# Feed-forward output bias moved to GpSimd; final residual sum and output store done in groups of four tiles

A Trainium2 kernel in raw Bass, reviewed for correctness before it was run.

## The reference

~~~python
import numpy as np
import jax
import jax.numpy as jnp
def _softmax(x, axis=-1):
    return jax.nn.softmax(x, axis=axis)
def _gelu(x):
    return jax.nn.gelu(x, approximate=True)
def _silu(x):
    return jax.nn.silu(x)
def _sigmoid(x):
    return jax.nn.sigmoid(x)
def _layernorm(x, axis=-1, eps=1e-05):
    m = jnp.mean(x, axis=axis, keepdims=True)
    v = jnp.var(x, axis=axis, keepdims=True)
    return (x - m) / jnp.sqrt(v + eps)
def _scatter_add(tgt, idx, src, axis=0):
    return tgt.at[idx].add(src)
def _segment_sum(src, seg, n):
    return jax.ops.segment_sum(src, seg, n)
kernel_name = 'mk_prb_d1_jaxref_r8_6dbaef'
def setup_inputs(seed: int=0):
    np.random.seed(seed)
    _w = jnp.asarray
    def _L0_attn_setup():
        import jax, jax.numpy as jnp
        import numpy as np
        B, S, E, H = (4, 128, 128, 16)
        D = E // H
        NEG_INF = -1000000000.0
        def _xavier(key, shape, fan_in, fan_out):
            a = (6.0 / (fan_in + fan_out)) ** 0.5
            return jax.random.uniform(key, shape, jnp.float32, -a, a)
        key = jax.random.key(seed)
        kx, kq, kk, kv, ko = jax.random.split(key, 5)
        x = jax.random.normal(kx, (B, S, E), jnp.float32)
        Wq = _xavier(kq, (H, D, D), D, D)
        Wk = _xavier(kk, (H, D, D), D, D)
        Wv = _xavier(kv, (H, D, D), D, D)
        W_O = _xavier(ko, (E, E), E, E)
        return {'x': x, 'Wq': Wq, 'Wk': Wk, 'Wv': Wv, 'W_O': W_O}
    _L0_attn_in = _L0_attn_setup()
    def _L0_ffn_setup():
        import jax, jax.numpy as jnp
        import numpy as np
        DIM = 128
        DEPTH = 6
        HEADS = 16
        DIM_HEAD = 64
        WINDOW = 32
        INNER = HEADS * DIM_HEAD
        DIM_INNER = int(DIM * 4 * 2 / 3)
        QK_SCALE = 8.0
        def shift_tokens(t):
            a, s = jnp.split(t, 2, -1)
            s = jnp.pad(s, ((0, 0), (1, 0), (0, 0)))[:, :-1]
            return jnp.concatenate([a, s], -1)
        def l2norm(t):
            return t / jnp.maximum(jnp.linalg.norm(t, axis=-1, keepdims=True), 1e-12)
        def rotate_half(x):
            x1, x2 = jnp.split(x, 2, -1)
            return jnp.concatenate([-x2, x1], -1)
        def rotary_tables(n):
            half = jnp.arange(0, DIM_HEAD, 2, dtype=jnp.float32)
            inv_freq = 1.0 / 10000.0 ** (half / DIM_HEAD)
            t = jnp.arange(n, dtype=jnp.float32)
            freqs = t[:, None] * inv_freq[None, :]
            freqs = jnp.concatenate([freqs, freqs], -1)
            base_scale = (half + 0.4 * DIM_HEAD) / (1.4 * DIM_HEAD)
            power = (t - n // 2) / (WINDOW // 2)
            scale = base_scale[None, :] ** power[:, None]
            scale = jnp.concatenate([scale, scale], -1)
            return (freqs, scale)
        def local_attention(q, k, v):
            b, h, n, d = q.shape
            w = WINDOW
            nw = n // w
            bq = q.reshape(b, h, nw, w, d)
            bk = k.reshape(b, h, nw, w, d)
            bv = v.reshape(b, h, nw, w, d)
            def look(t):
                p = jnp.pad(t, ((0, 0), (0, 0), (1, 0), (0, 0), (0, 0)))
                return jnp.concatenate([p[:, :, :nw], p[:, :, 1:]], axis=3)
            bk2, bv2 = (look(bk), look(bv))
            seq = jnp.arange(n).reshape(nw, w)
            seq_p = jnp.pad(seq, ((1, 0), (0, 0)), constant_values=-1)
            jt = jnp.concatenate([seq_p[:nw], seq_p[1:]], axis=1)
            it = seq[:, :, None]
            jb = jt[:, None, :]
            mask = (it < jb) | (it > jb + w) | (jb == -1)
            sim = jnp.einsum('bhwie,bhwje->bhwij', bq, bk2) * QK_SCALE
            sim = jnp.where(mask, -jnp.finfo(sim.dtype).max, sim)
            attn = jax.nn.softmax(sim, -1)
            out = jnp.einsum('bhwij,bhwje->bhwie', attn, bv2)
            return out.reshape(b, h, n, d)
        def attn_layer(x, Wqkv, qs, ksc, Wo):
            b, n, _ = x.shape
            qkv = x @ Wqkv
            q, k, v = jnp.split(qkv, 3, -1)
            sh = lambda t: t.reshape(b, n, HEADS, DIM_HEAD).transpose(0, 2, 1, 3)
            q, k, v = (sh(q), sh(k), sh(v))
            q = l2norm(q) * qs
            k = l2norm(k) * ksc
            freqs, scale = rotary_tables(n)
            cos, sin = (jnp.cos(freqs), jnp.sin(freqs))
            q = q * cos * scale + rotate_half(q) * sin * scale
            inv = 1.0 / scale
            k = k * cos * inv + rotate_half(k) * sin * inv
            out = local_attention(q, k, v)
            out = out.transpose(0, 2, 1, 3).reshape(b, n, INNER)
            return out @ Wo
        def ffn_layer(x, g, bln, W1, b1, W2, b2):
            mu = x.mean(-1, keepdims=True)
            var = ((x - mu) ** 2).mean(-1, keepdims=True)
            xn = (x - mu) / jnp.sqrt(var + 1e-05) * g + bln
            hg = xn @ W1 + b1
            a, gate = jnp.split(hg, 2, -1)
            return a * jax.nn.gelu(gate, approximate=False) @ W2 + b2
        key = jax.random.key(seed)
        ks = jax.random.split(key, 8)
        B, N = (2, 256)
        init = lambda k, shape: jax.random.normal(k, shape, jnp.float32) * 0.02
        return {'x': jax.random.normal(ks[0], (B, N, DIM), jnp.float32), 'Wqkv': init(ks[1], (DEPTH, DIM, 3 * INNER)), 'q_scale': jnp.ones((DEPTH, DIM_HEAD), jnp.float32), 'k_scale': jnp.ones((DEPTH, DIM_HEAD), jnp.float32), 'Wo': init(ks[2], (DEPTH, INNER, DIM)), 'ln_g': jnp.ones((DEPTH, DIM), jnp.float32), 'ln_b': jnp.zeros((DEPTH, DIM), jnp.float32), 'W1': init(ks[3], (DEPTH, DIM, 2 * DIM_INNER)), 'b1': jnp.zeros((DEPTH, 2 * DIM_INNER), jnp.float32), 'W2': init(ks[4], (DEPTH, DIM_INNER, DIM)), 'b2': jnp.zeros((DEPTH, DIM), jnp.float32)}
    _L0_ffn_in = _L0_ffn_setup()
    _d = {'L0_attn_x': _L0_attn_in['x'], 'L0_attn_Wq': _L0_attn_in['Wq'], 'L0_attn_Wk': _L0_attn_in['Wk'], 'L0_attn_Wv': _L0_attn_in['Wv'], 'L0_attn_W_O': _L0_attn_in['W_O'], 'L0_ffn_Wqkv': _L0_ffn_in['Wqkv'], 'L0_ffn_q_scale': _L0_ffn_in['q_scale'], 'L0_ffn_k_scale': _L0_ffn_in['k_scale'], 'L0_ffn_Wo': _L0_ffn_in['Wo'], 'L0_ffn_ln_g': _L0_ffn_in['ln_g'], 'L0_ffn_ln_b': _L0_ffn_in['ln_b'], 'L0_ffn_W1': _L0_ffn_in['W1'], 'L0_ffn_b1': _L0_ffn_in['b1'], 'L0_ffn_W2': _L0_ffn_in['W2'], 'L0_ffn_b2': _L0_ffn_in['b2']}
    _x0 = _d['L0_attn_x']
    _d['L0_attn_x'] = jax.random.normal(jax.random.fold_in(jax.random.key(seed), 1), (2, 1024, 128), dtype=_x0.dtype)
    del _x0
    return _d
def reference(L0_attn_x, L0_attn_Wq, L0_attn_Wk, L0_attn_Wv, L0_attn_W_O, L0_ffn_Wqkv, L0_ffn_q_scale, L0_ffn_k_scale, L0_ffn_Wo, L0_ffn_ln_g, L0_ffn_ln_b, L0_ffn_W1, L0_ffn_b1, L0_ffn_W2, L0_ffn_b2):
    def _L0_attn_ref(x, Wq, Wk, Wv, W_O):
        import jax, jax.numpy as jnp
        import numpy as np
        B, S, E, H = (4, 128, 128, 16)
        D = E // H
        NEG_INF = -1000000000.0
        def _xavier(key, shape, fan_in, fan_out):
            a = (6.0 / (fan_in + fan_out)) ** 0.5
            return jax.random.uniform(key, shape, jnp.float32, -a, a)
        b, s, e = x.shape
        h = Wq.shape[0]
        d = e // h
        xh = x.reshape(b, s, h, d).transpose(0, 2, 1, 3)
        Q = jnp.einsum('bhsd,hde->bhse', xh, Wq)
        K = jnp.einsum('bhsd,hde->bhse', xh, Wk)
        V = jnp.einsum('bhsd,hde->bhse', xh, Wv)
        scale = 1.0 / jnp.sqrt(jnp.asarray(d, x.dtype))
        scores = jnp.einsum('bhsd,bhtd->bhst', Q, K) * scale
        causal = jnp.tril(jnp.ones((s, s), bool))
        scores = jnp.where(causal, scores, NEG_INF)
        attn = jax.nn.softmax(scores, axis=-1)
        out = jnp.einsum('bhst,bhtd->bhsd', attn, V)
        cat = out.transpose(0, 2, 1, 3).reshape(b, s, e)
        scrambled = cat.transpose(0, 2, 1).reshape(b, s, e)
        return scrambled @ W_O
    def _L0_ffn_ref(x, Wqkv, q_scale, k_scale, Wo, ln_g, ln_b, W1, b1, W2, b2):
        import jax, jax.numpy as jnp
        import numpy as np
        DIM = 128
        DEPTH = 6
        HEADS = 16
        DIM_HEAD = 64
        WINDOW = 32
        INNER = HEADS * DIM_HEAD
        DIM_INNER = int(DIM * 4 * 2 / 3)
        QK_SCALE = 8.0
        def shift_tokens(t):
            a, s = jnp.split(t, 2, -1)
            s = jnp.pad(s, ((0, 0), (1, 0), (0, 0)))[:, :-1]
            return jnp.concatenate([a, s], -1)
        def l2norm(t):
            return t / jnp.maximum(jnp.linalg.norm(t, axis=-1, keepdims=True), 1e-12)
        def rotate_half(x):
            x1, x2 = jnp.split(x, 2, -1)
            return jnp.concatenate([-x2, x1], -1)
        def rotary_tables(n):
            half = jnp.arange(0, DIM_HEAD, 2, dtype=jnp.float32)
            inv_freq = 1.0 / 10000.0 ** (half / DIM_HEAD)
            t = jnp.arange(n, dtype=jnp.float32)
            freqs = t[:, None] * inv_freq[None, :]
            freqs = jnp.concatenate([freqs, freqs], -1)
            base_scale = (half + 0.4 * DIM_HEAD) / (1.4 * DIM_HEAD)
            power = (t - n // 2) / (WINDOW // 2)
            scale = base_scale[None, :] ** power[:, None]
            scale = jnp.concatenate([scale, scale], -1)
            return (freqs, scale)
        def local_attention(q, k, v):
            b, h, n, d = q.shape
            w = WINDOW
            nw = n // w
            bq = q.reshape(b, h, nw, w, d)
            bk = k.reshape(b, h, nw, w, d)
            bv = v.reshape(b, h, nw, w, d)
            def look(t):
                p = jnp.pad(t, ((0, 0), (0, 0), (1, 0), (0, 0), (0, 0)))
                return jnp.concatenate([p[:, :, :nw], p[:, :, 1:]], axis=3)
            bk2, bv2 = (look(bk), look(bv))
            seq = jnp.arange(n).reshape(nw, w)
            seq_p = jnp.pad(seq, ((1, 0), (0, 0)), constant_values=-1)
            jt = jnp.concatenate([seq_p[:nw], seq_p[1:]], axis=1)
            it = seq[:, :, None]
            jb = jt[:, None, :]
            mask = (it < jb) | (it > jb + w) | (jb == -1)
            sim = jnp.einsum('bhwie,bhwje->bhwij', bq, bk2) * QK_SCALE
            sim = jnp.where(mask, -jnp.finfo(sim.dtype).max, sim)
            attn = jax.nn.softmax(sim, -1)
            out = jnp.einsum('bhwij,bhwje->bhwie', attn, bv2)
            return out.reshape(b, h, n, d)
        def attn_layer(x, Wqkv, qs, ksc, Wo):
            b, n, _ = x.shape
            qkv = x @ Wqkv
            q, k, v = jnp.split(qkv, 3, -1)
            sh = lambda t: t.reshape(b, n, HEADS, DIM_HEAD).transpose(0, 2, 1, 3)
            q, k, v = (sh(q), sh(k), sh(v))
            q = l2norm(q) * qs
            k = l2norm(k) * ksc
            freqs, scale = rotary_tables(n)
            cos, sin = (jnp.cos(freqs), jnp.sin(freqs))
            q = q * cos * scale + rotate_half(q) * sin * scale
            inv = 1.0 / scale
            k = k * cos * inv + rotate_half(k) * sin * inv
            out = local_attention(q, k, v)
            out = out.transpose(0, 2, 1, 3).reshape(b, n, INNER)
            return out @ Wo
        def ffn_layer(x, g, bln, W1, b1, W2, b2):
            mu = x.mean(-1, keepdims=True)
            var = ((x - mu) ** 2).mean(-1, keepdims=True)
            xn = (x - mu) / jnp.sqrt(var + 1e-05) * g + bln
            hg = xn @ W1 + b1
            a, gate = jnp.split(hg, 2, -1)
            return a * jax.nn.gelu(gate, approximate=False) @ W2 + b2
        for i in range(DEPTH):
            x = attn_layer(shift_tokens(x), Wqkv[i], q_scale[i], k_scale[i], Wo[i]) + x
            x = ffn_layer(shift_tokens(x), ln_g[i], ln_b[i], W1[i], b1[i], W2[i], b2[i]) + x
        return x
    x = L0_attn_x
    xn = _layernorm(x, axis=-1)
    x = x + _L0_attn_ref(xn, L0_attn_Wq, L0_attn_Wk, L0_attn_Wv, L0_attn_W_O) + _L0_ffn_ref(xn, L0_ffn_Wqkv, L0_ffn_q_scale, L0_ffn_k_scale, L0_ffn_Wo, L0_ffn_ln_g, L0_ffn_ln_b, L0_ffn_W1, L0_ffn_b1, L0_ffn_W2, L0_ffn_b2)
    return x
_drawn_inputs = setup_inputs
def setup_inputs(seed=0):
    import zlib
    import numpy as np
    out = dict(_drawn_inputs(seed))
    spreads = {'L0_ffn_q_scale': (1.0, 0.6),
     'L0_ffn_k_scale': (1.0, 0.6),
     'L0_ffn_ln_g': (1.0, 0.6),
     'L0_ffn_ln_b': (0.0, 0.8),
     'L0_ffn_b1': (0.0, 0.8),
     'L0_ffn_b2': (0.0, 0.1)}
    factors = {'L0_ffn_W1': 3.713, 'L0_ffn_W2': 3.644}
    for name, (base, spread) in spreads.items():
        noise = np.random.default_rng([zlib.crc32(name.encode()), seed]).standard_normal(out[name].shape)
        drawn = base * np.exp(spread * noise) if base else spread * noise
        out[name] = jnp.asarray(drawn.astype(out[name].dtype))
    for name, factor in factors.items():
        out[name] = (out[name] * factor).astype(out[name].dtype)
    return out
~~~

## The kernel before

This version passed the check below.

Parts that the change does not touch are left out, as marked.

~~~python
from contextlib import ExitStack
import numpy as np
import concourse.bass as bass
from concourse import mybir
F32 = mybir.dt.float32
BF16 = mybir.dt.bfloat16
I32 = mybir.dt.int32
ALU = mybir.AluOpType
ACT = mybir.ActivationFunctionType
AX_X = mybir.AxisListType.X
P = 128
BANK = 512
PAIR = 2 * BANK
EPS = 1e-5
NORM_FLOOR = 1e-12
MASKED = -1e30
RSQRT_MAGIC = float(0x5F3759DF)
A_HEADS = 16
A_DIM = 8
A_SLOT = 32
A_PER_GROUP = P // A_SLOT
A_GROUPS = A_HEADS // A_PER_GROUP
HEADS = 16
HEAD_DIM = 64
HALF = HEAD_DIM // 2
WINDOW = 32
SIM_SCALE = 8.0
INNER = HEADS * HEAD_DIM
CHUNKS = INNER // P
WPT = P // WINDOW
GROUP = 4
# ... lines 32 to 59 left out
class Program:
    def __init__(self, nc, ctx):
        self.nc, self.ctx = nc, ctx
        self.queues = {e: [] for e in ("tensor", "vector", "scalar", "gpsimd", "sync")}
        self.done = {e: ctx.enter_context(nc.semaphore(f"{e}_done")) for e in ("tensor", "vector", "scalar", "gpsimd")}
        self.count = {e: 0 for e in self.done}
        self.seen = {e: {} for e in self.queues}
        self.dma = {}
    def wait(self, engine, marks):
        for key, sem, value in marks:
            if self.seen[engine].get(key, 0) < value:
                self.seen[engine][key] = value
                self.queues[engine].append(lambda e, sem=sem, value=value: e.wait_ge(sem, value))
    def run(self, engine, instruction, after=(), mark=True):
        self.wait(engine, after)
        if engine != "tensor" and self.count[engine]:
            self.wait(engine, [(engine, self.done[engine], self.count[engine])])
        if not mark:
            self.queues[engine].append(instruction)
            return None
        self.count[engine] += 1
        sem = self.done[engine]
        self.queues[engine].append(lambda e: instruction(e).then_inc(sem, 1))
        return (engine, sem, self.count[engine])
    def load(self, stream, out, in_, after=(), engine="sync"):
        if stream not in self.dma:
            self.dma[stream] = [self.ctx.enter_context(self.nc.semaphore(f"dma_{stream}")), 0]
# ... lines 87 to 89 left out
        self.wait(engine, after)
        self.queues[engine].append(lambda e: e.dma_start(out, in_).then_inc(sem, 16))
        return (f"dma_{stream}", sem, entry[1])
    def emit(self, block):
        for name in self.queues:
# ... lines 95 to 97 left out
            {"tensor": block.tensor, "vector": block.vector, "scalar": block.scalar,
             "gpsimd": block.gpsimd, "sync": block.sync}[name](body)
def build(nc, ins, out, scratch, parts_dram):
    x, consts, tab_c, tab_s = ins["x"], ins["consts"], ins["tab_c"], ins["tab_s"]
    batches, seq, dim = x.shape
    layers = ins["Wqkv"].shape[0]
    tiles = seq // P
    all_tiles = batches * tiles
    ff = ins["W2"].shape[1]
    ff_rows = [min(P, ff - P * c) for c in range((ff + P - 1) // P)]
    assert dim == P and ins["Wqkv"].shape[2] == 3 * INNER
    with ExitStack() as ctx:
        prog = Program(nc, ctx)
        run, load = prog.run, prog.load
        def sb(name, shape, dt=F32):
            return ctx.enter_context(nc.sbuf_tensor(name, shape, dt))
        banks = ctx.enter_context(nc.psum_tensor("banks", [P, 4, PAIR], F32))
# ... lines 115 to 118 left out
        def give(i, *marks):
            free_pairs.append((i, list(marks)))
        ARENA = 37 * PAIR + 8
        arena = sb("arena", [P, ARENA])
# ... lines 123 to 134 left out
        X = sb("X", [P, all_tiles, P])
# ... lines 136 to 138 left out
        MASKS = 3 * P + 4 * WINDOW
        PARTS = 3
        ROWS = A_DIM * PARTS * PARTS
        RING = 3 * A_PER_GROUP
        last_group = batches * A_GROUPS - 1
        QS, KS = {}, {}
# ... lines 145 to 151 left out
        RS = 2 * HEADS
        rs_h, rs_t, rs_g = sb("rs_h", [P, RS], I32), sb("rs_t", [P, RS]), sb("rs_g", [P, RS])
        def rsqrt(y, v, n, after=(), steps_on="vector"):
            h, t = rs_h[:, 0:n], rs_t[:, 0:n]
            run("vector", lambda e: e.tensor_scalar(h, v.bitcast(I32), 1, None, ALU.logical_shift_right), after)
            last = run("vector", lambda e: e.tensor_scalar(y.bitcast(I32), h, -1.0, RSQRT_MAGIC, ALU.mult, ALU.add), after)
            if steps_on == "gpsimd":
                t = rs_g[:, 0:n]
                for _ in range(3):
                    run("gpsimd", lambda e: e.tensor_tensor(t, y, y, ALU.mult), [last])
                    run("gpsimd", lambda e: e.tensor_tensor(t, t, v, ALU.mult))
                    run("gpsimd", lambda e: e.tensor_scalar(t, t, -0.5, 1.5, ALU.mult, ALU.add))
                    last = run("gpsimd", lambda e: e.tensor_tensor(y, y, t, ALU.mult))
                return last
            for _ in range(3):
                run("vector", lambda e: e.tensor_tensor(t, y, y, ALU.mult))
                run("vector", lambda e: e.scalar_tensor_tensor(out=t, in0=t, scalar=-0.5, in1=v, op0=ALU.mult, op1=ALU.mult))
                last = run("vector", lambda e: e.scalar_tensor_tensor(out=y, in0=t, scalar=1.5, in1=y, op0=ALU.add, op1=ALU.mult))
            return last
        stats = sb("stats", [P, 6])
        mean_var = sb("mean_var", [P, all_tiles, 2])
        ln_v, ln_r = sb("ln_v", [P, all_tiles]), sb("ln_r", [P, all_tiles])
        def norm_tiles(src, dst, n, after):
            for i in range(n):
                run("vector", lambda e, i=i: e.bn_stats(stats[:, :], src[:, i, :]), after if i == 0 else ())
                run("vector", lambda e, i=i: e.bn_aggr(mean_var[:, i, :], stats[:, :]))
            run("vector", lambda e: e.tensor_scalar(ln_v[:, 0:n], mean_var[:, 0:n, 1], EPS, None, ALU.add))
            rsqrt(ln_r[:, 0:n], ln_v[:, 0:n], n)
            for i in range(n):
                last = run("vector", lambda e, i=i: e.tensor_scalar(
                    dst[:, i, :], src[:, i, :], mean_var[:, i, 0:1], ln_r[:, i:i + 1], ALU.subtract, ALU.mult))
            return last
        x_ready = []
        w_qkv = sb("w_qkv", [P, 3 * INNER])
        w_o = [sb(f"w_o{s}", [P, CHUNKS, P]) for s in range(2)]
        w_1 = [sb(f"w_1{s}", [P, 2 * ff]) for s in range(2)]
        w_2 = [sb(f"w_2{s}", [P, len(ff_rows), P]) for s in range(2)]
        vecs = [sb(f"vecs{s}", [P, 2 + 2 * len(ff_rows)]) for s in range(2)]
        b2_all = [sb(f"b2_all{s}", [P, P]) for s in range(2)]
        qk_gain = sb("qk_gain", [P, 2, HEAD_DIM])
        tab_cl, tab_sl = sb("tab_cl", [P, tiles, 2, HEAD_DIM]), sb("tab_sl", [P, tiles, 2, HEAD_DIM])
        W = {}
        layer_end = {}
        used = {"qk": [], "v": [], "tabs": []}
        def load_layer(l):
# ... lines 197 to 207 left out
            load(f"w{s}", vecs[s][:, 1:2], ins["ln_b"][l].rearrange("(p a) -> p a", a=1))
            W[l] = load(f"w{s}", b2_all[s][:, :], ins["b2"][l:l + 1, :].to_broadcast([P, P]))
        def load_qkv(l):
            ready = {"qk": load("w_qk", w_qkv[:, 0:2 * INNER], ins["Wqkv"][l, :, 0:2 * INNER], used["qk"])}
            return ready
        def load_tables(l, ready):
            load("gain", qk_gain[:, 0, :], ins["q_scale"][l:l + 1, :].to_broadcast([P, HEAD_DIM]), used["tabs"])
            gain = load("gain", qk_gain[:, 1, :], ins["k_scale"][l:l + 1, :].to_broadcast([P, HEAD_DIM]))
            g = qk_gain[:, :, :].unsqueeze(1).to_broadcast([P, tiles, 2, HEAD_DIM])
            run("gpsimd", lambda e: e.tensor_tensor(tab_cl[:, :, :, :], base_c[:, :, :, :], g, ALU.mult), [gain, tabs_loaded] + used["tabs"])
            for d, s in ((0, HALF), (HALF, 0)):
                gs = qk_gain[:, :, s:s + HALF].unsqueeze(1).to_broadcast([P, tiles, 2, HALF])
                tabs = run("gpsimd", lambda e, d=d, gs=gs: e.tensor_tensor(
                    tab_sl[:, :, :, d:d + HALF], base_s[:, :, :, d:d + HALF], gs, ALU.mult))
            ready["tabs"] = tabs
# ... lines 223 to 233 left out
        VA = carve("A", tiles * A_HEADS * A_SLOT).rearrange("p (t h d) -> p t h d", h=A_HEADS, d=A_SLOT)
# ... lines 235 to 238 left out
        ya = carve("A", seq).rearrange("p (t d) -> p t d", d=P)
        cat = carve("A", all_tiles * P).rearrange("p (t d) -> p t d", d=P)
        for m, name in enumerate(("Wq", "Wk", "Wv")):
            w_in = load("w_a", w_rows[m], ins[name].rearrange("h d e -> (h d) e"))
        zeroed = run("gpsimd", lambda e: e.memset(w_pad, 0.0))
        for m in range(3):
            dst = w_pad[:, :, 0:A_DIM] if m == 2 else w_diag[m].rearrange("p (h d) -> p h d", d=A_DIM)
            w_loaded = run("gpsimd", lambda e, m=m, dst=dst: e.tensor_tensor(
                dst, w_rows[m].unsqueeze(1).to_broadcast([P, A_HEADS, A_DIM]), own_head, ALU.mult), [w_in, cst_loaded])
        ones_set = run("gpsimd", lambda e: e.memset(ones_b[0:PARTS, :], 1.0))
        wo_a_loaded = load("w_out_a", w_out_a, ins["W_O"])
        for s in range(RING):
# ... lines 251 to 262 left out
        def project(b):
            i, ps, marks = take()
            for t in range(tiles):
                tok = run("tensor", lambda e, ps=ps, t=t: e.transpose(ps[:, P * t:P * (t + 1)], X[:, b * tiles + t, :], ident),
                          marks + [ident_loaded, x_ready[b * tiles + t]])
            xnT_ready = run("scalar", lambda e, ps=ps: e.copy(xnT, ps), [tok] + a_state["xnT"])
            give(i, xnT_ready)
# ... lines 270 to 280 left out
        def project_v(b):
# ... lines 282 to 288 left out
            a_state["xnT"] = [tok]
            a_state["VA_ready"] = run("gpsimd", lambda e: e.memset(VA[:, :, :, A_DIM:A_DIM + 1], 1.0), [va])
        def load_stacks(b, g):
            for j in range(A_PER_GROUP):
# ... lines 293 to 296 left out
                for s in range(PARTS):
                    rows = slice(ROWS // PARTS * s, ROWS // PARTS * (s + 1))
                    load(f"stack{slot}", QS[slot][rows, :], q[:, s:s + 1, :].to_broadcast([A_DIM, PARTS, seq]), wait)
                done = load(f"stack{slot}", KS[slot][0:ROWS, :],
                            k.rearrange("d r n -> (d r) n").unsqueeze(0).to_broadcast([PARTS, ROWS // PARTS, seq]), wait)
                stack_ready[b, g, j] = done
        def row_maxima(b, g):
# ... lines 304 to 322 left out
            for t in range(tiles):
                tok = run("tensor", lambda e, ps=ps, t=t: e.transpose(ps[0:A_PER_GROUP, P * t:P * (t + 1)], mn[:, t, :], ident),
                          marks + [mx])
            rows4 = slice(0, A_PER_GROUP)
            v1, lo = split(ps[rows4], mp[rows4], m_rest[rows4], [tok], a_state.get(("mp", n_g % 2), []))
            give(i, v1)
# ... lines 329 to 334 left out
        def weigh(b, g):
            acc_i, acc, acc_marks = take()
            for kt in range(tiles):
                q0 = P * kt
                for j in range(A_PER_GROUP):
# ... lines 340 to 356 left out
                    give(i, ex)
                    late.append((j, kt, h, buf, spans, ex, turn))
                    a_state["turn"] = (turn + 1) % 4
                    if len(late) > 2:
# ... lines 361 to 374 left out
            last = run("vector", lambda e: e.tensor_tensor(
                cat[:, b * tiles:(b + 1) * tiles, :].rearrange("p t (g j d) -> p t g j d", j=A_PER_GROUP, d=A_DIM)[:, :, g],
                psv[:, :, :, 0:A_DIM], a_sum.unsqueeze(3).to_broadcast([P, tiles, A_PER_GROUP, A_DIM]), ALU.mult))
            give(i, last)
            a_state["VA"] = [tok]
# ... lines 380 to 389 left out
        def output_a(b):
# ... lines 391 to 397 left out
            y_ready = run("vector", lambda e, ps=ps: e.tensor_tensor(
                ya.rearrange("p t d -> p (t d)"), ps, xa.rearrange("p t d -> p (t d)"), ALU.add), [tok, xa_loaded] + was)
            give(i, y_ready)
            a_state["ya"] = [load("ya", scratch[b].rearrange("(e t) d -> e t d", t=tiles), ya, [y_ready]), y_ready]
            a_state["end"] = [tok, y_ready, a_state["ya"][0]]
        order = [(b, g) for b in range(batches) for g in range(A_GROUPS)]
        LAG = 12
# ... lines 405 to 422 left out
        for b in range(batches):
            xb = X[:, b * tiles:(b + 1) * tiles, :]
            x_ready += [norm_tiles(xb, xb, tiles, [x_loaded[b]])] * tiles
            if b == 0:
                c_ready = run("vector", lambda e: e.tensor_copy(cst_b[:, :], cst[:, 0:MASKS]), [cst_loaded])
                for m in range(2):
                    at = 3 * P + 2 * WINDOW * m
                    c_ready = run("vector", lambda e, m=m, at=at: e.tensor_copy(
                        win_b[:, m, :, :], cst_b[:, at:at + 2 * WINDOW].unsqueeze(1).to_broadcast([P, 8, 2 * WINDOW])))
                for _ in project(0):
                    pass
# ... lines 434 to 458 left out
        PB, QT = stack(HEADS, 2 * WINDOW), stack(CHUNKS, P)
# ... lines 460 to 462 left out
        PBT = stack(2 * INNER // 2)
        KT = [stack(CHUNKS, WINDOW + P) for s in range(2)]
        V = [stack(INNER) for s in range(3)]
# ... lines 466 to 468 left out
        OT = stack(CHUNKS, P)
        xf_n, xf_T = stack(GROUP, P), stack(GROUP * P)
        gel, uT = xf_n.rearrange("p t d -> p (t d)"), stack(len(ff_rows), GROUP * P)
        group_slots = [[(n_g * A_PER_GROUP + j) % RING for j in range(A_PER_GROUP)] for n_g in range(last_group - 2, last_group + 1)]
        for PT, slots in zip(PTs, group_slots):
            pt_zero = run("gpsimd", lambda e, PT=PT: e.memset(PT, 0.0), [m for slot in slots for m in stack_free[slot]])
        for b in range(batches):
            xs_zero = run("gpsimd", lambda e, b=b: e.memset(xsT[b][HEAD_DIM:P, 0:1], 0.0), early)
        def shifted(dst, b, half, after, free):
            i, ps, marks = take()
            for k in range(GROUP):
                t = b * tiles + half * GROUP + k
                tok = run("tensor", lambda e, ps=ps, k=k, t=t: e.transpose(ps[:, P * k:P * (k + 1)], X[:, t, :], ident),
                          marks + [x_ready[t]] + after)
            c0 = half * GROUP * P
            run("scalar", lambda e: e.copy(dst[0:64, c0:c0 + GROUP * P], ps[0:64, 0:GROUP * P]), [tok, xs_zero] + free)
            done = run("scalar", lambda e: e.copy(dst[64:P, c0 + 1:c0 + 1 + GROUP * P], ps[64:P, 0:GROUP * P]))
            give(i, done)
            return done
# ... lines 488 to 491 left out
        def attention_tile(l, b, t, ready, xs_ready):
            n = st["n"]
            st["n"] += 1
            s = l % 2
            first = t == 0
            lhs = xsT[b][:, P * t:P * (t + 1)]
            raw, rot = qk_raw[n % len(qk_raw)], qk_rot
            for m in range(2):
                i, ps, marks = take()
                for c in range(2):
                    at = m * INNER + BANK * c
                    tok = run("tensor", lambda e, ps=ps, c=c, at=at: e.matmul(
                        ps[:, BANK * c:BANK * (c + 1)], lhs, w_qkv[:, at:at + BANK], start=True, stop=True),
                        marks + [ready["qk"], xs_ready])
                run("scalar", lambda e, ps=ps, m=m: e.copy(raw[:, m, :], ps), [tok] + st["raw"][n % len(qk_raw)])
                sq = run("scalar", lambda e, ps=ps, m=m: e.activation(qk_sq[:, m, :], ps, ACT.Square), st["sq"])
                give(i, sq)
            used["qk"] = [tok]
            yield
            def heads(a):
                return a.rearrange("p m (h d) -> p (m h) d", d=HEAD_DIM)
            rd = run("vector", lambda e: e.tensor_reduce(ss[:, :], heads(qk_sq), AX_X, ALU.add), [sq] + st["rn"])
            st["sq"] = [rd]
            run("vector", lambda e: e.tensor_scalar(ss[:, :], ss[:, :], NORM_FLOOR ** 2, None, ALU.max))
            rn_ready = rsqrt(rn[:, :], ss[:, :], 2 * HEADS, st["rn"], "gpsimd")
            yield
            for m in range(2):
                qn = run("vector", lambda e, m=m: e.tensor_tensor(
                    raw[:, m, :].rearrange("p (h d) -> p h d", d=HEAD_DIM), raw[:, m, :].rearrange("p (h d) -> p h d", d=HEAD_DIM),
                    rn[:, HEADS * m:HEADS * (m + 1)].unsqueeze(2).to_broadcast([P, HEADS, HEAD_DIM]), ALU.mult), [rn_ready])
                for d, o in ((0, HALF), (HALF, 0)):
                    src = raw[:, m, :].rearrange("p (h d) -> p h d", d=HEAD_DIM)[:, :, o:o + HALF]
                    dst = qk_sw[:, m, :].rearrange("p (h d) -> p h d", d=HEAD_DIM)[:, :, d:d + HALF]
                    tb = tab_sl[:, t, m, d:d + HALF].unsqueeze(1).to_broadcast([P, HEADS, HALF])
                    sw = run("gpsimd", lambda e, dst=dst, src=src, tb=tb: e.tensor_tensor(dst, src, tb, ALU.mult),
                             [qn, ready["tabs"]] + st["sw"])
                st["swm"] = st.get("swm", {})
                st["swm"][m] = sw
            for m in range(2):
                rc = run("vector", lambda e, m=m: e.tensor_tensor(
                    rot[:, m, :].rearrange("p (h d) -> p h d", d=HEAD_DIM), raw[:, m, :].rearrange("p (h d) -> p h d", d=HEAD_DIM),
                    tab_cl[:, t, m, :].unsqueeze(1).to_broadcast([P, HEADS, HEAD_DIM]), ALU.mult),
                    [ready["tabs"]] + st["rot%d" % m])
            used["tabs"] = [sw, rc]
            st["rn"] = [rn_ready, rc]
            st["raw"][n % len(qk_raw)] = [sw, rc]
            swm = dict(st["swm"])
            yield
            rotated = {m: run("vector", lambda e, m=m: e.tensor_tensor(rot[:, m, :], rot[:, m, :], qk_sw[:, m, :], ALU.add), [swm[m]])
                       for m in (1, 0)}
            st["sw"] = [rotated[0]]
            yield
            kt_buf = KT[n % 2]
            for m in (1, 0):
                i, ps, marks = take()
                for c in range(CHUNKS):
                    tok = run("tensor", lambda e, ps=ps, c=c, m=m: e.transpose(
                        ps[:, P * c:P * (c + 1)], rot[:, m, P * c:P * (c + 1)], ident), marks + [rotated[m]])
                st["rot%d" % m] = [tok]
                if m:
                    k_ready = run("scalar", lambda e, ps=ps: e.copy(
                        kt_buf[:, :, WINDOW:WINDOW + P], ps.rearrange("p (c q) -> p c q", q=P)), [tok] + st["KT"][n % 2])
                    give(i, k_ready)
                else:
                    q_ready = run("scalar", lambda e, ps=ps: e.copy(QT.rearrange("p c q -> p (c q)"), ps), [tok] + st["QT"])
                    give(i, q_ready)
            if first:
                kp = run("gpsimd", lambda e: e.memset(kt_buf[:, :, 0:WINDOW], 0.0), st["KT"][n % 2])
            else:
                before = KT[(n - 1) % 2]
                kp = run("gpsimd", lambda e: e.tensor_copy(kt_buf[:, :, 0:WINDOW], before[:, :, P:P + WINDOW]),
                         st["KT"][n % 2] + [st["KTready"][(n - 1) % 2]])
            st["KTready"][n % 2] = k_ready
            yield
            i, ps, marks = take()
            for half in range(2):
                run("tensor", lambda e, ps=ps, half=half: e.matmul(
                    ps[:, BANK * half:BANK * (half + 1)], ident_b, win_b[:, int(first), :, :].rearrange("p c k -> p (c k)"),
                    start=True, stop=True), marks + [c_ready], mark=False)
            for c in range(CHUNKS):
                for half in range(2):
                    for w in range(WPT):
                        r = slice(64 * half, 64 * half + 64)
                        col = BANK * half + 2 * WINDOW * c
                        tok = run("tensor", lambda e, ps=ps, r=r, c=c, w=w, col=col: e.matmul(
                            ps[WINDOW * w:WINDOW * (w + 1), col:col + 2 * WINDOW], QT[r, c, WINDOW * w:WINDOW * (w + 1)],
                            kt_buf[r, c, WINDOW * w:WINDOW * (w + 2)], start=False, stop=True, skip_group_check=True),
                            [q_ready, k_ready, kp], mark=c == CHUNKS - 1 and w == WPT - 1 and half == 1)
            st["QT"] = [tok]
            st["KT"][n % 2] = [tok]
            st["KT"][(n - 1) % 2] = st["KT"][(n - 1) % 2] + [kp]
            sc = ps.rearrange("p (h k) -> p h k", k=2 * WINDOW)
            run("vector", lambda e: e.tensor_reduce(mx_t[:, :], sc, AX_X, ALU.max), [tok])
            sub = run("vector", lambda e: e.tensor_tensor(PB, sc, mx_t[:, :].unsqueeze(2).to_broadcast([P, HEADS, 2 * WINDOW]),
                                                          ALU.subtract), st["PB"])
            give(i, sub)
            i, ps, marks = take()
            for c in range(2):
                at = 2 * INNER + BANK * c
                tok = run("tensor", lambda e, ps=ps, c=c, at=at: e.matmul(
                    ps[:, BANK * c:BANK * (c + 1)], lhs, w_qkv[:, at:at + BANK], start=True, stop=True), marks + [ready["v"]])
            used["v"] = [tok]
            v, vp = V[n % 3], Vp[n % 3]
            v_ready = run("scalar", lambda e, ps=ps: e.copy(v, ps), [tok] + st["V"][n % 3])
            give(i, v_ready)
            if first:
                vp_marks = [run("gpsimd", lambda e: e.memset(vp[0:WINDOW, :], 0.0), st["Vp"][n % 3])]
            else:
                prev = V[(n - 1) % 3]
                vp_marks = [load(f"vp_head{n % 3}", vp[0:WINDOW, :], prev[P - WINDOW:P, :], st["Vp"][n % 3])]
            vp_marks.append(load(f"vp_body{n % 3}", vp[WINDOW:P, :], v[0:P - WINDOW, :], [v_ready] + st["Vp"][n % 3]))
            st["V"][n % 3] = [vp_marks[-1]]
            if not first:
                st["V"][(n - 1) % 3] = st["V"][(n - 1) % 3] + [vp_marks[0]]
            yield
            ex = run("scalar", lambda e: e.activation(PB, PB, ACT.Exp, scale=SIM_SCALE), [sub])
            yield
            run("vector", lambda e: e.tensor_reduce(sm_t[:, :], PB, AX_X, ALU.add), [ex])
            run("vector", lambda e: e.reciprocal(rs_o[:, :], sm_t[:, :]))
            run("vector", lambda e: e.tensor_tensor(PB, PB, rs_o[:, :].unsqueeze(2).to_broadcast([P, HEADS, 2 * WINDOW]), ALU.mult))
            bt = run("vector", lambda e: e.transpose(PBT, PB), st["PBT"])
            st["PB"] = [bt]
            yield
            PT = PTs[n % 2]
            for w in range(WPT):
                r = slice(WINDOW * w, WINDOW * (w + 1))
                pt = run("scalar", lambda e, r=r: e.copy(
                    PT[r, :, :, r].rearrange("p s h q -> p h s q"), PBT.rearrange("p (h s q) -> p h s q", s=2, q=WINDOW)[r]),
                    [bt, pt_zero] + st["PT"][n % 2])
            st["PBT"] = [pt]
            yield
            i, ps, marks = take()
            for c in range(CHUNKS):
                for src, prior in ((v, 0), (vp, 1)):
                    for half in range(2):
                        hh = half * CHUNKS + c
                        vs = slice(HEAD_DIM * (2 * c + half), HEAD_DIM * (2 * c + half + 1))
                        tok = run("tensor", lambda e, ps=ps, c=c, src=src, prior=prior, half=half, hh=hh, vs=vs: e.matmul(
                            ps[64 * half:64 * half + 64, P * c:P * (c + 1)], src[:, vs], PT[:, 1 - prior, hh, :],
                            start=not prior, stop=bool(prior)), marks + [pt, v_ready] + vp_marks, mark=c == CHUNKS - 1)
            st["PT"][n % 2] = [tok]
            st["V"][n % 3] = st["V"][n % 3] + [tok]
            st["Vp"][n % 3] = [tok]
            ot = run("scalar", lambda e, ps=ps: e.copy(OT.rearrange("p c q -> p (c q)"), ps), [tok] + st["OT"])
            give(i, ot)
            yield
            i, ps, marks = take()
            for c in range(CHUNKS):
                tok = run("tensor", lambda e, ps=ps, c=c: e.matmul(ps[:, 0:P], OT[:, c, :], w_o[s][:, c, :], start=c == 0,
                                                                   stop=c == CHUNKS - 1), marks + [ot, W[l]])
            st["OT"] = [tok]
            x_ready[b * tiles + t] = run("vector", lambda e, ps=ps: e.tensor_tensor(
                X[:, b * tiles + t, :], ps[:, 0:P], X[:, b * tiles + t, :], ALU.add), [tok])
            give(i, x_ready[b * tiles + t])
        xf_zero = []
        fst = {"xfT": [was_a] * 2, "xf_n": was_a, "xf_T": was_a, "uT": was_a}
        def feed_forward(l, b, half):
            s = l % 2
            xf = shifted(xfT[b], b, half, [], fst["xfT"][b] + xf_zero)
            yield
            c0 = half * GROUP * P
            i, ps, marks = take()
            for k in range(GROUP):
                tok = run("tensor", lambda e, ps=ps, k=k: e.transpose(
                    ps[:, P * k:P * (k + 1)], xfT[b][:, c0 + P * k:c0 + P * (k + 1)], ident), marks + [xf])
            fst["xfT"][b] = [tok]
            nd = norm_tiles(ps.rearrange("p (t d) -> p t d", d=P), xf_n, GROUP, [tok] + fst["xf_n"])
            give(i, nd)
            yield
            i, ps, marks = take()
            for k in range(GROUP):
                tok = run("tensor", lambda e, ps=ps, k=k: e.transpose(ps[:, P * k:P * (k + 1)], xf_n[:, k, :], ident), marks + [nd])
            gel_free = [tok]
            xt = run("vector", lambda e, ps=ps: e.tensor_scalar(xf_T[:, :], ps[:, 0:BANK], vecs[s][:, 0:1], vecs[s][:, 1:2],
                                                                ALU.mult, ALU.add), [tok, W[l]] + fst["xf_T"])
            give(i, xt)
            yield
            for c, n in enumerate(ff_rows):
                i, ps, marks = take()
                for m in range(2):
                    at = m * ff + P * c
                    tok = run("tensor", lambda e, ps=ps, m=m, at=at, n=n: e.matmul(
                        ps[0:n, BANK * m:BANK * (m + 1)], w_1[s][:, at:at + n], xf_T[:, :], start=True, stop=True),
                        marks + [xt, W[l]])
                nf = len(ff_rows)
                ge = run("scalar", lambda e, ps=ps, n=n, c=c: e.activation(
                    gel[0:n, :], ps[0:n, BANK:PAIR], ACT.Gelu, bias=vecs[s][0:n, 2 + nf + c:3 + nf + c]), [tok, W[l]] + gel_free)
                u = run("vector", lambda e, ps=ps, n=n, c=c: e.scalar_tensor_tensor(
                    out=uT[0:n, c, :], in0=ps[0:n, 0:BANK], scalar=vecs[s][0:n, 2 + c:3 + c], in1=gel[0:n, :],
                    op0=ALU.add, op1=ALU.mult), [ge] + fst["uT"])
                gel_free = fst["xf_n"] = [u]
                give(i, u)
            fst["xf_T"] = [tok]
            yield
            i, ps, marks = take()
            for k in range(GROUP):
                for c, n in enumerate(ff_rows):
                    tok = run("tensor", lambda e, ps=ps, k=k, c=c, n=n: e.matmul(
                        ps[:, P * k:P * (k + 1)], uT[0:n, c, P * k:P * (k + 1)], w_2[s][0:n, c, :], start=c == 0,
                        stop=c == len(ff_rows) - 1), marks + [u])
            fst["uT"] = [tok]
            t0 = b * tiles + half * GROUP
            xg = X[:, t0:t0 + GROUP, :]
            add = run("vector", lambda e, ps=ps: e.tensor_tensor(xg, ps[:, 0:BANK].rearrange("p (t d) -> p t d", d=P), xg, ALU.add),
                      [tok])
            give(i, add)
            add = run("vector", lambda e: e.tensor_tensor(xg, xg, b2_all[s][:, :].unsqueeze(1).to_broadcast([P, GROUP, P]), ALU.add))
            for k in range(GROUP):
                x_ready[t0 + k] = add
            layer_end[l] = [tok, add]
        AGE = dict(project=0, norm=1, rotate=1, add=2, turn=2, score=3, exp=4, weigh=4, spread=5, gather=6, output=7)
        ORDER = ["norm", "exp", "spread", "add", "output", "gather", "weigh", "score", "feed_forward", "turn", "rotate", "project"]
        groups = tiles // GROUP
        xs_free = [early] * batches
        started = {}
        ff_jobs, ff_done = [], set()
        def feed_forward_stage():
            for job, name in list(ff_jobs):
                if next(job, "end") == "end":
                    ff_jobs.remove((job, name))
                    ff_done.add(name)
                    if name[1:] == (batches - 1, groups - 1) and name[0] + 2 < layers:
                        load_layer(name[0] + 2)
        def step(now):
            for stage in ORDER:
                if stage == "feed_forward":
                    feed_forward_stage()
                elif now - AGE[stage] in started:
                    job, (l, b, t) = started[now - AGE[stage]]
                    next(job, None)
                    if stage == "output" and t % GROUP == GROUP - 1:
                        ff_jobs.append((feed_forward(l, b, t // GROUP), (l, b, t // GROUP)))
        def finish_a():
            for _ in weighing:
                pass
            was_a.extend(a_state["end"])
            for b in range(batches):
                xf_zero[:] = [run("gpsimd", lambda e, b=b: e.memset(xfT[b][HEAD_DIM:P, 0:1], 0.0), was_a)]
        now = 0
        for l in range(layers):
            ready = load_qkv(l) if l else ready0
            for b in range(batches):
                for t in range(tiles):
                    if t % GROUP == 0:
                        while l and (l - 1, b, t // GROUP) not in ff_done:
                            step(now)
                            now += 1
                        xs_ready = shifted(xsT[b], b, t // GROUP, [], xs_free[b] + used["v"])
                    if l and (b, t) == (0, AGE["score"]):
                        ready["v"] = load("w_v", w_qkv[:, 2 * INNER:3 * INNER], ins["Wqkv"][l, :, 2 * INNER:3 * INNER], used["v"])
                    started[now] = attention_tile(l, b, t, ready, xs_ready), (l, b, t)
                    step(now)
                    now += 1
                    if l and (b, t) == (0, 0):
                        load_tables(l, ready)
                    if now == 1:
                        finish_a()
        while len(ff_done) < layers * batches * groups:
            step(now)
            now += 1
        stores = []
        YA = qk_sq.rearrange("p m (t d) -> p (m t) d", d=P)
        ya_loaded = load("ya_back", YA, scratch.rearrange("b (t p) d -> p (b t) d", p=P), was_a + st["sq"])
        for t in range(all_tiles):
            fin = run("vector", lambda e, t=t: e.tensor_tensor(YA[:, t, :], X[:, t, :], YA[:, t, :], ALU.add), [ya_loaded, x_ready[t]])
        stores.append(load("out", out.rearrange("b (t p) d -> p (b t) d", p=P), YA, [fin]))
        prog.wait("sync", stores + was_a + [proj[k] for k in proj])
        with nc.Block() as block:
            prog.emit(block)
NAMES = {"L0_attn_Wq": "Wq", "L0_attn_Wk": "Wk", "L0_attn_Wv": "Wv", "L0_attn_W_O": "W_O", "L0_ffn_Wqkv": "Wqkv",
         "L0_ffn_q_scale": "q_scale", "L0_ffn_k_scale": "k_scale", "L0_ffn_Wo": "Wo", "L0_ffn_ln_g": "ln_g",
         "L0_ffn_ln_b": "ln_b", "L0_ffn_W1": "W1", "L0_ffn_b1": "b1", "L0_ffn_W2": "W2", "L0_ffn_b2": "b2",
         "L0_attn_x": "x"}
def kernel(**inputs):
    import concourse.bacc as bacc
    from concourse.bass_utils import run_bass_kernel_spmd
    nc = bacc.Bacc("TRN2", target_bir_lowering=False, num_devices=1)
    arrays = {short: np.ascontiguousarray(inputs[name]) for name, short in NAMES.items()}
    shape = arrays["x"].shape
    arrays["consts"] = mask_constants()
    arrays["tab_c"], arrays["tab_s"] = rotary_constants(shape[1])
    ins = {n: nc.dram_tensor(n, a.shape, mybir.dt.from_np(a.dtype), kind="ExternalInput").ap() for n, a in arrays.items()}
    out = nc.dram_tensor("out", shape, F32, kind="ExternalOutput").ap()
    scratch = nc.dram_tensor("scratch", shape, F32, kind="Internal").ap()
    parts_dram = nc.dram_tensor("parts_dram", [shape[0], 2, P, 3, shape[1]], BF16, kind="Internal").ap()
    build(nc, ins, out, scratch, parts_dram)
    result = run_bass_kernel_spmd(nc, [arrays], core_ids=[0])
    return result.results[0]["out"]
~~~

## The change

The change takes the `b2` bias add of the feed-forward block off the busy Vector queue and runs it on GpSimd, behind the Vector add that drains PSUM into `X`. It also replaces sixteen per-tile final adds and one whole-output store with four adds over `GROUP` tiles. Each group's store starts as soon as its own sum is ready.

~~~diff
--- before.py
+++ after.py
@@ -694,9 +694,9 @@
             xg = X[:, t0:t0 + GROUP, :]
             add = run("vector", lambda e, ps=ps: e.tensor_tensor(xg, ps[:, 0:BANK].rearrange("p (t d) -> p t d", d=P), xg, ALU.add),
                       [tok])
             give(i, add)
-            add = run("vector", lambda e: e.tensor_tensor(xg, xg, b2_all[s][:, :].unsqueeze(1).to_broadcast([P, GROUP, P]), ALU.add))
+            add = run("gpsimd", lambda e: e.tensor_tensor(xg, xg, b2_all[s][:, :].unsqueeze(1).to_broadcast([P, GROUP, P]), ALU.add), [add])
             for k in range(GROUP):
                 x_ready[t0 + k] = add
             layer_end[l] = [tok, add]
         AGE = dict(project=0, norm=1, rotate=1, add=2, turn=2, score=3, exp=4, weigh=4, spread=5, gather=6, output=7)
@@ -751,11 +751,14 @@
             now += 1
         stores = []
         YA = qk_sq.rearrange("p m (t d) -> p (m t) d", d=P)
         ya_loaded = load("ya_back", YA, scratch.rearrange("b (t p) d -> p (b t) d", p=P), was_a + st["sq"])
-        for t in range(all_tiles):
-            fin = run("vector", lambda e, t=t: e.tensor_tensor(YA[:, t, :], X[:, t, :], YA[:, t, :], ALU.add), [ya_loaded, x_ready[t]])
-        stores.append(load("out", out.rearrange("b (t p) d -> p (b t) d", p=P), YA, [fin]))
+        for t0 in range(0, all_tiles, GROUP):
+            g = slice(t0, t0 + GROUP)
+            fin = run("vector", lambda e, g=g: e.tensor_tensor(YA[:, g, :], X[:, g, :], YA[:, g, :], ALU.add),
+                      [ya_loaded] + [x_ready[t] for t in range(t0, t0 + GROUP)])
+            b, first = divmod(t0, tiles)
+            stores.append(load("out", out[b, P * first:P * (first + GROUP), :].rearrange("(t p) d -> p t d", p=P), YA[:, g, :], [fin]))
         prog.wait("sync", stores + was_a + [proj[k] for k in proj])
         with nc.Block() as block:
             prog.emit(block)
 NAMES = {"L0_attn_Wq": "Wq", "L0_attn_Wk": "Wk", "L0_attn_Wv": "Wv", "L0_attn_W_O": "W_O", "L0_ffn_Wqkv": "Wqkv",
~~~

## The check

The check is the build for the chip, then a run in the instruction-level simulator with its race detector on. The run must end, and the outputs must be finite and agree with the reference within bounds. The ways it can end:

A. it passes
B. a data race: two accesses to the same memory (SBUF, PSUM or DRAM) that nothing orders, a PSUM bank conflict among them
C. a semaphore race: a wait that different increments can meet, or an increment or clear that is not ordered with a wait and can change what the wait sees
D. deadlock or hang: instructions wait on each other for ever, whether the build finds the cycle, the simulator stops, or the run times out
E. NaN or inf turns up in an output or on the way
F. wrong values: finite, but they differ from the reference by more than the check allows
G. a read of memory that was never written or still holds another tile's data, or an access out of bounds
H. the build refuses the kernel: no space, an operand or instruction that the hardware rules do not allow, or a check of the builder such as low-precision accumulation
I. the chip stops the program with an error

## The review, before the run

**Bias add on GpSimd.** The new instruction waits on `[add]`, the Vector PSUM add, so its read and write of `xg` follow Vector's write. `run` also waits on GpSimd's own count. The PSUM pair is given back on the first `add`, the Vector one, and GpSimd touches only `X` and `b2_all`, both in SBUF.

**Later users of X.** Both `shifted` calls wait on `x_ready[t]`, which for the next layer's `shifted` is now a GpSimd mark. The attention output add on Vector waits only on `[tok]` and on Vector's own count; that count used to cover it against the bias add. The order still holds: TensorE waited on `x_ready` for the four transposes of that group, and the matmul behind `tok` comes later in the same queue. The `ff_done` loop makes sure the mark exists before the next layer's `shifted` is traced. The feed-forward transposes of `X` precede the `w_2` matmul behind `tok`, so write-after-read is closed as well.

**b2_all and layer weights.** GpSimd never waits on `W[l]` directly. Vector did so for `xt`, and the Vector add that GpSimd waits on comes after it. `layer_end[l] = [tok, add]` now carries the GpSimd mark. That mark follows the Vector reads of `vecs`, and through them the Gelu reads, so a reload two layers on remains ordered provided it waits on `layer_end` as before.

**Deadlock.** Every wait names an instruction traced earlier, and all queues run in order, so no cycle can form.

**Shapes.** `YA` is [128, 16, 128]. With `tiles` = 8, `divmod(t0, tiles)` gives (0,0), (0,4), (1,0), (1,4). Each store moves [128, 4, 128] to a disjoint range of 512 rows of `out`. The lambda binds `g`. Rebinding `b` leaves it at 1, its value after the earlier loops, so a late-bound closure would not change.

**YA contents.** Each add waits on `ya_loaded` and four `x_ready` marks, and each store waits on its own `fin`. Later adds write other slices. Arithmetic and dtype are unchanged.

**The store semaphore.** This is the place that deserves the least trust. All four stores use stream `"out"`, hence one semaphore `dma_out`. The marks returned by `load` are 16, 32, 48 and 64, and all four are kept in `stores`. `prog.wait("sync", stores + ...)` walks them in ascending order. The `seen` filter drops none, so the sync queue gets `wait_ge` 16, 32, 48 and 64 after all four `dma_start` calls.

Nothing makes one store wait for the completion of the one before. Each waits only for its Vector add, so up to four transfers can be adding to `dma_out` when the wait for 16 is evaluated. The mark 16 is meant to say that the first store landed, yet the increments of any store, or a mixture, can meet it. The same holds for 32 and 48; only 64 is unambiguous. The Trainium skill's page on DMA bandwidth and descriptors says completion is not FIFO per issuing engine and asks for one semaphore per in-flight slot.

The visible older code avoids this pattern. `gain`, `w_a`, `w{s}` and `stack{slot}` issue several loads but wait only on the last total. `vp_head{n % 3}` and `vp_body{n % 3}` are split by role and slot although both issue from sync. The second `ya` store is ordered after the first through `was`. Before the change, `"out"` had one transfer and one wait at 16.

The final wait at 64 still protects the data, so values would be right. A detector that checks what can satisfy each wait should nevertheless object to the wait at 16. The remaining doubt is whether it treats transfers of one queue as finishing in order. A stream name per group, or keeping only the last mark, would remove the ambiguity.

Chances: A 0.27, B 0.05, C 0.60, D 0.01, E 0.01, F 0.02, G 0.01, H 0.02, I 0.01.

Forecast: C

## The result

The version failed with a semaphore race.

~~~text
SemaphoreRace: SP (I-33372) waits for semaphore $152 dma_out >= 16, which can be met by SP (I-33363) (incremented it to 16) and also by SP (I-33369) (incremented it to 64): on hardware the wait may pass after either.
~~~

## The repair

A later version passed the same check. Against the failing version:

~~~diff
--- before.py
+++ after.py
@@ -751,19 +751,19 @@
             now += 1
         stores = []
         YA = qk_sq.rearrange("p m (t d) -> p (m t) d", d=P)
         ya_loaded = load("ya_back", YA, scratch.rearrange("b (t p) d -> p (b t) d", p=P), was_a + st["sq"])
         for t0 in range(0, all_tiles, GROUP):
             g = slice(t0, t0 + GROUP)
             fin = run("vector", lambda e, g=g: e.tensor_tensor(YA[:, g, :], X[:, g, :], YA[:, g, :], ALU.add),
                       [ya_loaded] + [x_ready[t] for t in range(t0, t0 + GROUP)])
             b, first = divmod(t0, tiles)
-            stores.append(load("out", out[b, P * first:P * (first + GROUP), :].rearrange("(t p) d -> p t d", p=P), YA[:, g, :], [fin]))
+            stores.append(load(f"out{t0 // GROUP}", out[b, P * first:P * (first + GROUP), :].rearrange("(t p) d -> p t d", p=P), YA[:, g, :], [fin]))
         prog.wait("sync", stores + was_a + [proj[k] for k in proj])
         with nc.Block() as block:
             prog.emit(block)
 NAMES = {"L0_attn_Wq": "Wq", "L0_attn_Wk": "Wk", "L0_attn_Wv": "Wv", "L0_attn_W_O": "W_O", "L0_ffn_Wqkv": "Wqkv",
          "L0_ffn_q_scale": "q_scale", "L0_ffn_k_scale": "k_scale", "L0_ffn_Wo": "Wo", "L0_ffn_ln_g": "ln_g",
          "L0_ffn_ln_b": "ln_b", "L0_ffn_W1": "W1", "L0_ffn_b1": "b1", "L0_ffn_W2": "W2", "L0_ffn_b2": "b2",
          "L0_attn_x": "x"}
 def kernel(**inputs):
     import concourse.bacc as bacc
~~~

## Why

The fault is the new store in the final loop, `stores.append(load("out", out[b, P * first:P * (first + GROUP), :]...`, together with `prog.wait("sync", stores + was_a + [proj[k] for k in proj])`.

The loop runs `range(0, all_tiles, GROUP)` with 16 tiles and a `GROUP` of 4, so four stores are issued on the one stream `"out"`. `load` keeps one semaphore per stream, and every `dma_start` on it carries `then_inc(sem, 16)`. The marks returned are therefore 16, 32, 48 and 64 on `dma_out`, and all four are kept in `stores`.

`Program.wait` emits a wait whenever `self.seen[engine].get(key, 0) < value`. The four marks share a key and arrive in ascending order, so each exceeds the one before and none is dropped. The sync queue holds four stores first, then waits for 16, 32, 48 and 64.

Each store waits before issue only for its own `fin`. No store waits for the completion of an earlier one, and no wait on `dma_out` stands between them. When the wait for 16 is evaluated, any of the four transfers may have added its share.

The message says this. The wait `dma_out >= 16` can be met by the increment that took the semaphore to 16, and also by the one that took it to 64. By the count above these belong to the first and the fourth store. The mark 16 was meant to say that the first store had landed, but it has no such meaning while four transfers share the count.

The version before the change had one store on `"out"` and one wait at 16, so only one increment could meet it.

The repair changes one expression, the stream name: `load(f"out{t0 // GROUP}", ...)`. With `t0` at 0, 4, 8 and 12 the names are `out0` to `out3`. Each stream gets its own semaphore and its own key, receives one increment of 16 and has one wait at 16. Each of these four waits then names exactly one transfer. This is a cure of the ambiguity, because the condition tested now means what the mark says.

What the program waits for in the end is the same in both versions, namely all four stores. In the failing version the wait for 64 already gave that, since the four stores add 64 in all.

The split into four transfers does harm only because they share a semaphore and each mark is waited on; the other changed lines have no part in the fault. The bias add moved to `run("gpsimd", ...)`, the Vector adds over four tiles, the `divmod(t0, tiles)` addressing and the split into four transfers all stand unchanged in the version that passed.

Another remedy would keep the single stream and pass only the last mark to `prog.wait`, leaving a lone wait for 64. The `gain` loads, two on one stream with only the second mark kept, have that shape in a version that passed. For `dma_out` it is not run.

The evidence does not settle whether the waits for 32 and 48 would also be reported, since the message names only the wait for 16. It also does not show the output values of the failing version.

## On a chip

Probably no harm to the result here: the wait for 16 may pass early, but the code places only further waits after it on the sync queue, and `dma_out >= 64` holds only once all four stores have landed. The early pass itself can happen, since the Trainium skill's page on DMA bandwidth and descriptors states that two DMAs in flight on one semaphore can fill each other's count; it would do harm if anything relied on the first store alone. This rests on the code and that page, and no chip run is shown.

## The review in hindsight

The review named the place, the mechanism and the letter. The deciding step was to write the four marks out as 16, 32, 48 and 64, and then to run them through the `seen` filter: "The `seen` filter drops none, so the sync queue gets `wait_ge` 16, 32, 48 and 64 after all four `dma_start` calls." From there it asked which increments can meet the first wait, and it kept that question apart from whether the data is safe.

It left open whether the detector treats transfers of one queue as finishing in order. The message shows that sharing a queue did not excuse the wait: two increments issued from SP are both accepted as meeting it. It does not say how the detector models completion order within a queue. Its first suggested remedy, a stream name per group, is the repair that passed.

At least one statement went beyond the printed lines: "The second `ya` store is ordered after the first through `was`." The line that defines `was` is among those left out, so this was an inference. The forecast did not depend on it.

## What to carry to other kernels

When one DMA is split into several on the same semaphore, list the value of every mark and every wait that is really emitted, then ask which increments can meet each wait. While several transfers are in flight on it, issue order on one queue does not make an intermediate value mean that a given transfer has landed; the total of all transfers issued on that semaphore does. Give each transfer in flight its own semaphore, which passed here. A later wait for the total may protect the data, but it does not make the earlier waits acceptable to the check.
